# A change to a kernel

A Trainium2 kernel in raw Bass. Each change is traced through the code before it is run; then its result is given, and at the end why.

## The inputs

From the reference program:

~~~python
kernel_name = 'mk_flamingo_gated_d4_seqx_r8_b01a31'
~~~

The reference program's inputs, by name, type and shape:

~~~text
x: float32 [2, 512, 128]
ctx_768: float32 [2, 154, 96]
mask_1x1xSxS2_bk0: bool [1, 1, 512, 154]
g_xattn: float32 [4]
g_ffn: float32 [4]
L0_xattn_Wq: float32 [128, 1024]
L0_xattn_Wk: float32 [96, 1024]
L0_xattn_Wv: float32 [96, 1024]
L0_xattn_Wo: float32 [1024, 128]
L0_xattn_bo: float32 [128]
L0_ffn_weight: float32 [128, 128]
L0_ffn_bias: float32 [128]
L1_xattn_ln_gamma: float32 [128]
L1_xattn_ln_beta: float32 [128]
L1_xattn_Wq: float32 [128, 1024]
L1_xattn_Wkv: float32 [96, 2048]
L1_xattn_Wo: float32 [1024, 128]
L1_xattn_bo: float32 [128]
L1_ffn_sim_matrix: float32 [128, 16]
L1_ffn_gates: float32 [16]
L1_ffn_q_proj: float32 [16, 128, 64]
L1_ffn_k_proj: float32 [16, 128, 64]
L1_ffn_v_proj: float32 [16, 128, 64]
L1_ffn_o_proj: float32 [16, 64, 128]
L2_xattn_Wq: float32 [128, 128]
L2_xattn_Wk: float32 [128, 96]
L2_xattn_Wv: float32 [128, 96]
L2_xattn_Wo: float32 [128, 128]
L2_xattn_bo: float32 [128]
L2_ffn_shared_up: float32 [2, 64, 128]
L2_ffn_shared_down: float32 [2, 128, 64]
L2_ffn_routed_up: float32 [16, 64, 128]
L2_ffn_routed_down: float32 [16, 128, 64]
L2_ffn_router_w: float32 [16, 128]
L3_xattn_w_q: float32 [128, 128]
L3_xattn_b_q: float32 [128]
L3_xattn_w_k: float32 [96, 128]
L3_xattn_b_k: float32 [128]
L3_xattn_w_v: float32 [96, 128]
L3_xattn_b_v: float32 [128]
L3_xattn_w_o: float32 [128, 128]
L3_xattn_b_o: float32 [128]
L3_ffn_W_r: float32 [128, 128]
L3_ffn_W_k: float32 [128, 128]
L3_ffn_W_v: float32 [128, 128]
L3_ffn_mu_r: float32 [128]
L3_ffn_mu_k: float32 [128]
~~~

## The kernel

This version passes the check below. Parts that the changes do not touch are left out, as marked.

~~~python
import numpy as np
import concourse.bass as bass
from concourse import mybir
from concourse.alu_op_type import AluOpType as ALU
F32 = mybir.dt.float32
BF16 = mybir.dt.bfloat16
F16 = mybir.dt.float16
FP8 = mybir.dt.float8e4
U8 = mybir.dt.uint8
ACT = mybir.ActivationFunctionType
AX = mybir.AxisListType
P = 128
B, SEQ, C = 2, 512, 128
TILES = B * SEQ // P
TPB = SEQ // P
KEYS, KPAD = 154, 160
KREM = KPAD - P
CTX = 96
NE = 16
# ... lines 20 to 24 left out
UNITS = [h // 4 for h in HEADS]
UNIT0 = [TILES * sum(UNITS[:l]) for l in range(4)]
# ... lines 27 to 31 left out
    at = 0
# ... lines 33 to 53 left out
def build(nc, x, w128, w96, rows, mask, cf32, cbf, out):
    def sb(name, shape, dt=F32):
        return nc.alloc_sbuf_tensor(name, shape, dt)
# ... lines 57 to 60 left out
    X = sb("X", [P, TILES, C])
# ... lines 62 to 70 left out
    half = sb("half", [P, 1])
    G = [sb(f"G{s}", [P, B, 16, KEYS]) for s in range(2)]
    VOM = [sb(f"VOM{s}", [P, B, 16, C]) for s in range(2)]
    VOR = [sb(f"VOR{s}", [P, B, 4, C]) for s in range(2)]
    WOM = sb("WOM", [P, 5, 4 * C])
    KT = sb("KT", [P, 2, B, KPAD])
    VT = sb("VT", [P, 2, B, KPAD])
# ... lines 78 to 100 left out
    w8T = sb("w8T", [P, C], BF16)
    u16 = sb("u16", [P, 2, C], F16)
    ub = sb("ub", [P, 2, C])
# ... lines 104 to 110 stand in the diff
    T3 = sb("T3", [96, 2, SEQ], BF16)
    t3a = sb("t3a", [NE, SEQ])
    t3b = sb("t3b", [NE, SEQ], BF16)
    q1 = sb("q1", [64, SEQ])
    k1 = sb("k1", [64, SEQ])
    v1 = sb("v1", [P, TPB, 64])
# ... lines 117 to 122 left out
    bank = [psum[:, i, :] for i in range(8)]
    def w(name, n=None, off=0):
        at, size = W128[name]
        at += GROUP_SHIFT[max(i for i in range(4) if at >= GROUP_AT[i])]
        return w128_sb[:, at + off:at + off + (size if n is None else n)]
    def wc(name, n=None, off=0):
        at, size = W96[name]
        return w96_sb[0:CTX, at + off:at + off + (size if n is None else n)]
    at = W96["wk0"][0]
    ys, PC, PCT, ge = (w96_sb[:, at + i * 2 * SEQ:at + (i + 1) * 2 * SEQ].rearrange("p (s n) -> p s n", s=2) for i in range(4))
    def row(name):
        at, size = ROWS[name]
        return rows_sb[:, at:at + size]
    ident = cf_sb[:, 0:P]
# ... lines 137 to 147 left out
    names = ("warm_ready", "setup_pool", "mask_ready", "tgh_ready", "tg_ready", "botg_ready", "w8_step", "w8_ready",
             "kv_psum", "kt_sb", "vt_sb", "g_psum", "g_sb", "vo_psum", "vom_sb", "vor_sb", "wom_sb",
             "stats", "mvs", "ves", "rstds", "lnout", "fstats", "fmvs", "fves", "frstds", "flnout", "f0_upd", "f3_upd", "rwt_sb", "xt_psum", "xt_sb", "q_psum", "q_sb",
# ... lines 151 to 157 stand in the diff
    def ln_index(l, t, second=False):
        return [0, 8, 24, 32][l] + (2 * t + second if l == 1 else t)
    def dve_ln_stats(dve, n, src):
# ... lines 161 to 163 left out
    def pool_ln(pool, n):
        pool.wait_ge(S["mvs"], n + 1)
        pool.tensor_scalar(ve[:, n % 2, :], mv[:, n % 2, 1:2], LN_EPS, 1.0, ALU.add, ALU.mult).then_inc(S["ves"], 1)
        pool.wait_ge(S["ves"], n + 1)
        pool.tensor_tensor(rstd[:, n % 2, :], ve[:, n % 2, :], half[:, :], ALU.pow).then_inc(S["rstds"], 1)
    def dve_ln_apply(dve, n, src, dst):
        dve.wait_ge(S["rstds"], n + 1)
        dve.tensor_scalar(dst, src, mv[:, n % 2, 0:1], rstd[:, n % 2, :], ALU.subtract, ALU.mult).then_inc(S["lnout"], 1)
    def dve_f_stats(dve, l, t):
# ... lines 173 to 177 left out
        dve.bn_stats(st6f[:, n % 2, :], X[:, t, :]).then_inc(S["fstats"], 1)
        dve.wait_ge(S["fstats"], n + 1)
        dve.bn_aggr(mvf[:, n % 2, :], st6f[:, n % 2, :]).then_inc(S["fmvs"], 1)
    def pool_f_ln(pool, l, t):
        n = TILES * l + t
        pool.wait_ge(S["fmvs"], n + 1)
        pool.tensor_scalar(vef[:, n % 2, :], mvf[:, n % 2, 1:2], LN_EPS, 1.0, ALU.add, ALU.mult).then_inc(S["fves"], 1)
        pool.wait_ge(S["fves"], n + 1)
        pool.tensor_tensor(rstdf[:, n % 2, :], vef[:, n % 2, :], half[:, :], ALU.pow).then_inc(S["frstds"], 1)
    def dve_f_apply(dve, l, t):
# ... lines 188 to 194 left out
        dve.tensor_scalar(xf[:, n % 2, :], X[:, t, :], mvf[:, n % 2, 0:1], rstdf[:, n % 2, :], ALU.subtract, ALU.mult).then_inc(S["flnout"], 1)
    bank6_read = [(S["vom_sb"], 16)]
    def bank6(pe, sem_name, count):
        pe.wait_ge(*bank6_read[0])
        bank6_read[0] = (S[sem_name], count)
    KV0 = [0, 8, 16, 17, 18]
    WARM, WARM2 = 12, 2
    warm = sb("warm", [P, 512], BF16)
    HEAD2 = 8
    def pe_pre16(pe):
        def kv(n):
            l, blk = divmod(n, HEAD2)
# ... lines 207 to 214 left out
        for i in range(WARM):
            pe.matmul(bank[7][:, :], warm[:, 0:P], warm[:, :], start=True, stop=True)
        kv(0)
        for i in range(WARM2):
            pe.matmul(bank[7][:, :], warm[:, 0:P], warm[:, :], start=True, stop=True)
        for n in range(2 * HEAD2):
            l, blk = divmod(n, HEAD2)
            if l == 0 and blk % 4 == 0:
                pe.wait_ge(in_w0[blk // 4], 32)
            elif blk == 0:
# ... lines 225 to 228 left out
            for j in range(2):
                r = slice(64 * j, 64 * j + 64)
                mm = pe.matmul(bank[2 + j][:, 0:B * KEYS], w(f"wqT{l}", 128, 128 * blk)[r, :], KT[r, n % 2, :, 0:KEYS],
                               start=True, stop=True)
            mm.then_inc(S["g_psum"], 1)
# ... lines 234 to 245 left out
            for b in range(B):
                for j in range(2):
                    r = slice(64 * j, 64 * j + 64)
                    q = 32 * (2 * (blk % 2) + j)
                    mm = pe.matmul(bank[5 + 2 * j][q:q + 32, b * C:(b + 1) * C], VT[r, n % 2, b, P:KPAD],
                                   w(f"wo{l}", 128, 128 * blk)[r, :], start=True, stop=True)
            mm.then_inc(S["vo_psum"], 1)
# ... lines 253 to 278 left out
    def dve_setup(dve):
        dve.wait_ge(in_mask, 16)
        dve.tensor_scalar(maskb[:, :, :], mask_u8[:, :, :], -LOWEST, LOWEST, ALU.mult, ALU.add).then_inc(S["mask_ready"], 1)
# ... lines 282 to 286 left out
        dve.tensor_scalar(wt[2][:, 0:NE], sg[:, :], 1.0, None, ALU.add).then_inc(S["sg_1"], 1)
# ... lines 288 to 305 left out
        dve.tensor_tensor(w8T[:, :], wt[0][:, :], wt[1][:, :], ALU.add).then_inc(S["w8_ready"], 1)
# ... lines 307 to 335 left out
    def pe_pre1_unit(pe, l, k):
# ... lines 337 to 345 left out
        for j in range(4):
            mm = pe.matmul(bank[3][32 * j:32 * j + 32, 0:C], VT[:, n % 2, b, P:KPAD], WOM[:, WOM0[l] + g, j * C:(j + 1) * C], start=True, stop=True)
        mm.then_inc(S["vo_psum"], 1)
# ... lines 349 to 359 left out
    def pool_pre1_wo(pool):
        pool.wait_ge(in_w[3], 16)
        for l in (2, 3):
            hm = hm2 if l == 2 else hm3
            for g in range(UNITS[l]):
                last = pool.tensor_tensor(WOM[:, WOM0[l] + g, :].rearrange("p (h c) -> p h c", h=4),
# ... lines 366 to 368 left out
    def dve_pre1_kv(dve, l):
# ... lines 370 to 372 left out
        if l == 3:
            dve.tensor_scalar(VT[:, n % 2, :, :], vsrc, w("bv3"), None, ALU.add).then_inc(S["vt_sb"], 1)
        else:
            dve.tensor_copy(VT[:, n % 2, :, :], vsrc).then_inc(S["vt_sb"], 1)
    def pool_pre1_g(pool, l):
# ... lines 378 to 380 left out
        for b in range(B):
            last = pool.tensor_tensor(G[l % 2][:, b, 0:HEADS[l], :],
# ... lines 383 to 393 left out
    def pre1(eng, kind, b, i):
        part, l, k = PRE1[(b, i)]
        if kind == "pe" and i == START:
            eng.wait_ge(S["ys_ready"], (NE + 8) * b + NE)
# ... lines 398 to 411 left out
    def pe_scores(pe, l, t, g):
        u = UNIT0[l] + UNITS[l] * t + g
        a = TILES * l + t
        pe.wait_ge(S["exps"], u + 1)
        if g == 0:
            pe.wait_ge(S["q_sb"] if l >= 2 else S["xt_sb"], (a + 1) if l < 2 else (a - 2 * TILES + 1))
# ... lines 418 to 422 left out
        for i in range(2):
            dst = sview(u)[i][:, 0:2 * KEYS]
            h = 4 * g + 2 * i
            mm = pe.matmul(dst, lhs, G[l % 2][:, t // TPB, h:h + 2, :], start=True, stop=(l != 1))
            if l == 1:
                mm = pe.matmul(dst, identb, maskb[:, t % TPB, :].unsqueeze(1).to_broadcast([P, 2, KEYS]),
                               start=False, stop=True)
        mm.then_inc(S["scores"], 1)
    def dve_max(dve, l, t, g):
        u = UNIT0[l] + UNITS[l] * t + g
        dve.wait_ge(S["scores"], u + 1)
        dve.wait_ge(S["exps"], u + 1)
        last = dve.tensor_reduce((nmr if l == 1 else nm)[:, u % 2, :].rearrange("p (i h) -> p i h", i=2),
                                 psum[:, 2 * (u % 2):2 * (u % 2) + 2, 0:2 * KEYS].rearrange("p i (h k) -> p i h k", h=2), AX.X, ALU.max, negate=True)
        if l == 1:
            last.then_inc(S["rawmax"], 1)
            dve.wait_ge(S["rawmax"], u - UNIT0[1] + 1)
            last = dve.tensor_scalar(nm[:, u % 2, :], nmr[:, u % 2, :], MASKED_ROW, None, ALU.min)
        last.then_inc(S["negmax"], 1)
    def act_exp(act, l, t, g, half):
        u = UNIT0[l] + UNITS[l] * t + g
        if half == 0:
# ... lines 445 to 447 left out
        for j in (2 * half, 2 * half + 1):
            a = act.activation(E[:, u % 2, j, 0:KEYS], sview(u)[j // 2][:, (j % 2) * KEYS:(j % 2 + 1) * KEYS], ACT.Exp,
                               bias=nm[:, u % 2, j:j + 1], accum_out=rs[:, u % 2, j:j + 1])
        if half == 1:
            a.then_inc(S["exps"], 1)
    def dve_norm(dve, l, t, g):
        u = UNIT0[l] + UNITS[l] * t + g
        dve.wait_ge(S["exps"], u + 3)
# ... lines 456 to 458 left out
        r = rr[:, u % 2, :].unsqueeze(2)
        dve.tensor_tensor(NM[:, u % 2, :, :], E[:, u % 2, :, 0:P], r.to_broadcast([P, 4, P]), ALU.mult)
        dve.tensor_tensor(NR[:, u % 2, :, 0:KEYS - P], E[:, u % 2, :, P:KEYS], r.to_broadcast([P, 4, KEYS - P]), ALU.mult).then_inc(S["probs"], 1)
    def pe_turn(pe, l, t, g):
        u = UNIT0[l] + UNITS[l] * t + g
# ... lines 464 to 470 stand in the diff
    def act_pt(act, l, t, g):
        u = UNIT0[l] + UNITS[l] * t + g
        act.wait_ge(S["pt_psum"], u + 3)
        act.wait_ge(S["pv"], u + 1)
        act.activation(PT[:, u % 2, :, :], psum[:, 4:6, :].rearrange("p b q -> p (b q)")[:, 0:5 * P].rearrange("p (j q) -> p j q", j=5), ACT.Copy).then_inc(S["pt_sb"], 1)
    def pe_pv(pe, l, t, g):
        u = UNIT0[l] + UNITS[l] * t + g
# ... lines 478 to 485 left out
        pe.wait_ge(S["pt_sb"], u + 3)
# ... lines 487 to 492 left out
    def pool_xbias(pool, l, t):
# ... lines 494 to 497 left out
        pool.tensor_tensor(X[:, t, :], X[:, t, :], bo_tg[:, l, :], ALU.add).then_inc(S["xbias"], 1)
    def dve_xupd(dve, l, t):
        a = TILES * l + t
        dve.wait_ge(S["pv"], 2 + UNIT0[l] + UNITS[l] * (t + 1))
        dve.wait_ge(S["xbias"], a + 1)
        dve.scalar_tensor_tensor(X[:, t, :], bank[7][:, 0:C], tg[:, l:l + 1], X[:, t, :],
                                 ALU.mult, ALU.add).then_inc(S["xupd"], 1)
# ... lines 505 to 533 left out
    def pe_xT(pe, l, t):
# ... lines 535 to 538 left out
        pe.transpose(bank[6][:, 0:P], xn[:, t % 2, :], ident).then_inc(S["xt_psum"], 1)
    def act_xT(act, l, t):
        a = TILES * l + t
        act.wait_ge(S["xt_psum"], a + 3)
        if l < 2:
            if a >= 2:
                act.wait_ge(S["scores"], UNIT0[l] + UNITS[l] * t - UNITS[l] if t >= 1 else UNIT0[l] - UNITS[l - 1])
        elif a - 2 * TILES >= 2:
            act.wait_ge(S["q_psum"], a - 2 * TILES - 1)
        src = bank[6][:, 0:P]
        if l == 1:
            act.activation(xT[:, t % 2, :], src, ACT.Identity, bias=w("beta"), scale=w("gamma")).then_inc(S["xt_sb"], 1)
# ... lines 551 to 564 stand in the diff
    def act_q(act, l, t):
        if l < 2:
            return
        q = TILES * (l - 2) + t
        act.wait_ge(S["q_psum"], q + 1)
        if q >= 2:
            act.wait_ge(S["scores"], UNIT0[l] + UNITS[l] * (t - 1) if t >= 1 else UNIT0[l] - UNITS[l - 1])
        src = qbank(l, t)
        if l == 3:
            act.activation(qT[:, t % 2, :], src, ACT.Identity, bias=bq_s[:, :], scale=SCALE[l]).then_inc(S["q_sb"], 1)
        else:
            act.activation(qT[:, t % 2, :], src, ACT.Copy, scale=SCALE[l]).then_inc(S["q_sb"], 1)
    bq_s = sb("bq_s", [P, 1])
# ... lines 578 to 591 stand in the diff
                if kind == "act":
                    ((nothing, nothing, nothing, act_xT) if l == 1 else (nothing, nothing, act_xT, act_q))[p](eng, l, tile)
    def attention(layers, eng, kind, first, last):
        us = [(l, t, g) for l in layers for t in range(TILES) for g in range(UNITS[l])]
        n = len(us)
        per = UNITS[layers[0]]
        for i in range(first, n + last):
            if kind != "dve":
                prepare(eng, kind, layers, i)
                for at, l in enumerate(layers):
                    ahead(eng, kind, l, i - at * TILES * per)
                    gate(eng, kind, l, 0, i - at * TILES * per)
# ... lines 604 to 611 stand in the diff
                    pe_f3_v(eng, tile_at(3, i, 7))
                if 3 <= i < n + 3:
                    pe_pv(eng, *us[i - 3])
            if kind == "act":
                if 0 <= i < n:
# ... lines 617 to 624 stand in the diff
                if 4 <= i < n + 4 and us[i - 4][2] == per - 1:
                    dve_xupd(eng, *us[i - 4][0:2])
                prepare(eng, kind, layers, i)
                for at, l in enumerate(layers):
                    ahead(eng, kind, l, i - at * TILES * per)
                if 0 <= i < n:
                    dve_max(eng, *us[i])
                if 1 <= i < n + 1:
                    dve_norm(eng, *us[i - 1])
                for at, l in enumerate(layers):
                    gate(eng, kind, l, 0, i - at * TILES * per)
# ... lines 636 to 645 stand in the diff
        at = GATE[(l, b)]
        m = 2 * (l - 1) + b
        if i == at["norm"] and kind == "pool" and l == 1:
            pool_f1_norm(eng, b)
        if i == at["logits"] and kind == "pe":
            pe_logits(eng, l, b)
        if kind == "dve":
            for part, when in enumerate(at["a"]):
                if i == when and l == 1:
                    dve_gate1a(eng, b, part)
                elif i == when:
                    dve_gate2a(eng, b)
            for part, when in enumerate(at["b"]):
                if i == when and l == 1:
                    dve_gate1b(eng, b)
                elif i == when:
                    dve_gate2b(eng, b, part)
        if i == at["exp"] and kind == "act":
            (act_gate1 if l == 1 else act_gate2)(eng, b)
        if i == at["turn"]:
            if kind == "pe":
                pe_rwT(eng, m)
            if kind == "act":
                act_rwT(eng, m)
            if kind == "pool" and m != 2:
                pool_t3(eng, m)
        if i == at["place"] and kind == "dve":
            (dve_t3 if m == 2 else dve_t3_place)(eng, m)
# ... lines 674 to 676 left out
    def ahead(eng, kind, l, i):
        per = UNITS[l]
        def tile(at):
            return tile_at(l, i, at)
        if kind == "dve" and tile(0) is not None:
            dve_f_stats(eng, l, tile(0))
        if kind == "pool" and tile(0) is not None:
            pool_f_ln(eng, l, tile(0))
        if kind == "dve" and tile(1) is not None:
            dve_f_apply(eng, l, tile(1))
            if l == 0:
                dve_f0_fp8(eng, tile(1))
        turn = tile([5, 3, 2, 2][l])
        if kind == "pe" and turn is not None:
            (pe_f0_turn if l == 0 else pe_y)(eng, l, turn)
        if kind == "act" and turn is not None:
            (act_f0 if l == 0 else act_y)(eng, l, turn)
        if l == 0 and tile(6) is not None:
            if kind == "pe":
                pe_f0(eng, tile(6))
            if kind == "dve":
                dve_f0_out(eng, tile(6))
        if l == 1:
            sim_norm(eng, kind, i)
        if l == 3 and kind == "dve":
            if tile(8) is not None:
                dve_f3_out(eng, tile(8))
            if tile(6) is not None:
                dve_f3_square(eng, tile(6))
            if tile(3) is not None:
                dve_f3_mix(eng, tile(3))
        if l == 3 and kind == "pe" and tile(5) is not None:
            pe_f3_rk(eng, tile(5))
        if l == 3 and kind == "act" and tile(5) is not None:
            act_f3(eng, tile(5))
    def sim_norm(eng, kind, i):
        if kind == "dve" and i == 3:
            eng.wait_ge(in_w[2], 16)
            eng.tensor_tensor(wt[1][:, 0:NE], w("sim"), w("sim"), ALU.mult).then_inc(S["sim_sq"], 1)
            eng.memset(wt[0][:, :], 1.0).then_inc(S["sim_sq"], 1)
        if kind == "pe" and i == 4:
            eng.wait_ge(S["sim_sq"], 2)
            bank6(eng, "sim_ve", 1)
            eng.matmul(bank[6][:, 0:NE], wt[0][:, :], wt[1][:, 0:NE], start=True, stop=True).then_inc(S["sim_psum"], 1)
        if kind == "dve" and i == 4:
            eng.wait_ge(S["sim_psum"], 1)
            eng.memset(wt[3][:, 0:NE], -0.5)
            eng.tensor_scalar(wt[2][:, 0:NE], bank[6][:, 0:NE], 1e-24, None, ALU.max).then_inc(S["sim_ve"], 1)
        if kind == "pool" and i == 4:
            eng.wait_ge(S["sim_ve"], 1)
            eng.tensor_tensor(simN[:, :], wt[2][:, 0:NE], wt[3][:, 0:NE], ALU.pow).then_inc(S["sim_pw"], 1)
        if kind == "dve" and i == 6:
            eng.wait_ge(S["sim_pw"], 1)
            eng.tensor_tensor(simN[:, :], simN[:, :], w("sim"), ALU.mult).then_inc(S["sim_ready"], 1)
    def dve_f0_fp8(dve, t):
        dve.wait_ge(S["flnout"], t + 1)
        dve.tensor_copy(x8[:, t % 2, :], xf[:, t % 2, :], saturate=False).then_inc(S["f8"], 1)
# ... lines 734 to 737 left out
    def dve_f0_out(dve, t):
# ... lines 739 to 741 left out
        dve.tensor_tensor(ub[:, t % 2, :], u16[:, t % 2, :], row("ffn_bias"), ALU.add).then_inc(S["f0_b"], 1)
        dve.wait_ge(S["f0_b"], t + 1)
        dve.scalar_tensor_tensor(X[:, t, :], ub[:, t % 2, :], tg[:, 4:5], X[:, t, :], ALU.mult, ALU.add).then_inc(S["f0_upd"], 1)
# ... lines 745 to 760 left out
    def pe_y(pe, l, t):
# ... lines 762 to 764 left out
        pe.transpose(bank[6][:, 0:P], xf[:, t % 2, :], ident).then_inc(S["y_psum"], 1)
    def act_y(act, l, t):
# ... lines 767 to 769 left out
        act.activation(YT[:, b, 1 + i * P:1 + (i + 1) * P], bank[6][:, 0:P], ACT.Copy).then_inc(S["y_sb"], 1)
# ... lines 771 to 777 left out
    def pe_logits(pe, l, b):
# ... lines 779 to 783 left out
        bank6(pe, "gate", GATE_READ[m])
        for i in range(TPB):
            mm = pe.matmul(bank[6][:, i * NE:(i + 1) * NE], YT[:, b, 1 + i * P:1 + (i + 1) * P], weights, start=True, stop=True)
        mm.then_inc(S["lg_psum"], 1)
    GATE_READ = [1, 14, 28, 34]
    def pe_rwT(pe, m):
# ... lines 790 to 796 stand in the diff
        if m >= 1:
            act.wait_ge(S["t3_ready"], m)
# ... lines 799 to 803 left out
    def pool_t3(pool, m):
# ... lines 805 to 810 left out
        pool.tensor_tensor(t3a[:, :], t3c[:, :], t3h[:, :], ALU.subtract).then_inc(S["t3_pool"], 1)
# ... lines 812 to 814 left out
        pool.tensor_tensor(t3l[:, :], t3a[:, :], t3b[:, :], ALU.subtract).then_inc(S["t3_pool"], 1)
    def dve_t3_place(dve, m):
        dve.wait_ge(S["t3_pool"], 4 * [0, 1, 2, 2][m] + 4)
        if T3_READ[m]:
            dve.wait_ge(S["r_psum"], T3_READ[m])
# ... lines 820 to 822 left out
    def dve_t3(dve, m):
        dve.wait_ge(S["rwt_sb"], m + 1)
        dve.wait_ge(S["r_psum"], T3_READ[m])
# ... lines 826 to 828 left out
        dve.tensor_tensor(t3a[:, :], t3c[:, :], t3b[:, :], ALU.subtract).then_inc(S["t3_step"], 1)
# ... lines 830 to 833 left out
        dve.tensor_tensor(T3[64:64 + NE, m % 2, :], t3a[:, :], t3b[:, :], ALU.subtract).then_inc(S["t3_ready"], 1)
# ... lines 835 to 840 left out
    def gate_links(dve, at):
        step = [at]
        def link(ins):
            step[0] += 1
            ins.then_inc(S["gate"], 1)
            dve.wait_ge(S["gate"], step[0])
        return link
    def dve_gate1a(dve, b, part):
        link = gate_links(dve, 13 * b + (0, 3, 6)[part])
        lg, _, rp, fb, hard = (gt[i][:, :, :] for i in range(5))
        if part == 0:
# ... lines 852 to 857 left out
            link(dve.tensor_scalar(gt[6][:, :, :], lg, 0.0, None, ALU.max))
        if part == 1:
            for i in range(TPB):
                last = dve.max(m8[:, i, :], gt[0][:, i, :])
            link(last)
            link(dve.tensor_copy(mr[:, :, 0:2], m8[:, :, 0:2]))
            for i in range(TPB):
                last = dve.match_replace(gt[2][:, i, :], mr[:, i, :], gt[0][:, i, :], -3e38)
            link(last)
        if part == 2:
            link(dve.tensor_scalar(col[0][:, :, :], m8[:, :, 0:1], 0.0, None, ALU.is_le))
            link(dve.tensor_scalar(fb, rp, -1e38, None, ALU.is_lt))
            link(dve.tensor_tensor(rp, fb, col[0][:, :, :].to_broadcast([P, TPB, NE]), ALU.mult))
            link(dve.tensor_scalar(hard, lg, 0.0, None, ALU.is_gt))
            link(dve.tensor_tensor(fb, rp, hard, ALU.add))
    def dve_gate1b(dve, b):
        link = gate_links(dve, 13 * b + 11)
        ex, fb, wgt = (gt[i][:, :, :] for i in (1, 3, 5))
        dve.wait_ge(S["gate_act"], b + 1)
        link(dve.tensor_tensor(wgt, fb, ex, ALU.mult))
# ... lines 878 to 884 stand in the diff
    R1 = NE + 8
    def rbank(r):
        return bank[2 + r % 2]
    def pe_select(pe, r, sel, t3):
        pe.wait_ge(S["t3_ready"], t3)
        if r >= 2:
# ... lines 891 to 896 stand in the diff
                ahead(eng, kind, 1, 4 * TILES + 4 + e)
# ... lines 898 to 903 stand in the diff
        for e in range(NE):
            if e + 1 < NE:
                pe_select(pe, r0 + e + 1, sel1[:, e + 1, :], b + 1)
            if b == 0:
# ... lines 908 to 920 stand in the diff
            dve.wait_ge(S["r_psum"], r + 1)
            if NE * b + e >= 2:
                dve.wait_ge(S["qkv_psum"], NE * b + e - 1)
            dve.tensor_tensor(ys[:, e % 2, :], YT[:, b, 1:], rbank(r)[:, :], ALU.mult).then_inc(S["ys_ready"], 1)
            if b == 0:
# ... lines 926 to 942 stand in the diff
        pe.matmul(cbank(k)[:, i * P:(i + 1) * P], identb, causal, start=False, stop=True).then_inc(S["cs"], 1)
    def pe_f1_attn(pe, b):
        pre1(pe, "pe", b, START)
        pe_f1_scores(pe, b, 0)
        for i in range(TPB):
# ... lines 948 to 950 left out
            pe.wait_ge(S["cexp"], k + 1)
            if k >= 1:
                pe.wait_ge(S["ct_sb"], k)
            for j in range(i + 1):
                mm = pe.transpose(bank[1][:, j * P:(j + 1) * P], PC[:, k % 2, j * P:(j + 1) * P], ident)
            mm.then_inc(S["ct_psum"], 1)
            pre1(pe, "pe", b, i)
            pe.wait_ge(S["ct_sb"], k + 1)
            if k >= 1:
                pe.wait_ge(S["adup_ready"], k)
            for j in range(i + 1):
                mm = pe.matmul(bank[7][:, 0:64], PCT[:, k % 2, j * P:(j + 1) * P], v1[:, j, :], start=(j == 0), stop=(j == i))
            mm.then_inc(S["ca_psum"], 1)
# ... lines 964 to 967 left out
    def pe_f1_turn(pe, b, i):
        k = TPB * b + i
        pe.wait_ge(S["adup_ready"], k + 1)
        bank6(pe, "at_sb", k + 1)
        pe.transpose(bank[6][:, 0:P], adup[:, :, :], ident).then_inc(S["at_psum"], 1)
    def dve_f1_attn(dve, b):
        def tile_max(i):
            k = TPB * b + i
            dve.wait_ge(S["cs"], k + 1)
            dve.tensor_reduce(col[3][:, i, :], cbank(k)[:, 0:(i + 1) * P], AX.X, ALU.max, negate=True).then_inc(S["cmax"], 1)
        pre1(dve, "dve", b, START)
        tile_max(0)
        for i in range(TPB):
# ... lines 981 to 984 left out
            dve.wait_ge(S["cexp"], k + 1)
            dve.reciprocal(col[2][:, i, :], col[1][:, i, :]).then_inc(S["cr"], 1)
            dve.wait_ge(S["cr"], B + k + 1)
            dve.wait_ge(S["ca_psum"], k + 1)
            if k >= 1:
                dve.wait_ge(S["at_psum"], k)
            dve.tensor_scalar(adup[:, :, :], bank[7][:, 0:64].unsqueeze(1).to_broadcast([P, 2, 64]), col[2][:, i, :], None,
                              ALU.mult).then_inc(S["adup_ready"], 1)
        pre1(dve, "dve", b, END)
    def act_f1_attn(act, b):
        def tile_exp(i):
            k = TPB * b + i
            act.wait_ge(S["cmax"], k + 1)
            if k >= 2:
                act.wait_ge(S["ct_psum"], k - 1)
            act.activation(PC[:, k % 2, 0:(i + 1) * P], cbank(k)[:, 0:(i + 1) * P], ACT.Exp, bias=col[3][:, i, :],
                           accum_out=col[1][:, i, :]).then_inc(S["cexp"], 1)
# ... lines 1002 to 1004 left out
        act.wait_ge(S["qkv_psum"], NE * (b + 1))
        act.activation(q1[:, :], bank[4][0:64, :], ACT.Copy, scale=0.125).then_inc(S["q1_sb"], 1)
        pre1(act, "act", b, START)
        tile_exp(0)
        for i in range(TPB):
# ... lines 1010 to 1012 left out
            act.wait_ge(S["ct_psum"], k + 1)
            if k >= 2:
                act.wait_ge(S["ca_psum"], k - 1)
            act.activation(PCT[:, k % 2, 0:(i + 1) * P], bank[1][:, 0:(i + 1) * P], ACT.Copy).then_inc(S["ct_sb"], 1)
# ... lines 1017 to 1021 left out
    def pe_f1_out(pe, b):
# ... lines 1023 to 1026 left out
        for e in range(8):
            if e + 1 < 8:
                pe_select(pe, r0 + e + 1, sel2[:, e + 1, :], b + 1)
            pe.wait_ge(S["ys_ready"], r0 + e + 1)
            if e == 0 and b >= 1:
                pe.wait_ge(S["xupd"], XDONE["a1"] + b)
            for i in range(TPB):
                mm = pe.matmul(bank[5][:, i * C:(i + 1) * C], ys[:, e % 2, i * P:(i + 1) * P], w("o", 128, 128 * e),
                               start=(e == 0 and i == 0), stop=(e == 7), skip_group_check=True)
            mm.then_inc(S["o_psum"], 1)
    def dve_f1_out(dve, b):
        for e in range(8):
            r = R1 * b + NE + e
            dve.wait_ge(S["r_psum"], r + 1)
            if e == 0:
                dve.wait_ge(S["at_sb"], TPB * (b + 1))
# ... lines 1043 to 1048 stand in the diff
        dve.scalar_tensor_tensor(X[:, TPB * b:TPB * (b + 1), :], bank[src][:, :].rearrange("p (t c) -> p t c", t=TPB),
                                 tg[:, gate:gate + 1], X[:, TPB * b:TPB * (b + 1), :], ALU.mult, ALU.add).then_inc(S["xupd"], 1)
    def dve_gate2a(dve, b):
# ... lines 1052 to 1055 left out
        link(dve.tensor_reduce(col[0][:, :, 0], lgp, AX.X, ALU.max))
        link(dve.tensor_tensor(gt[0][:, :, :], lgp, col[0][:, :, :].to_broadcast([P, TPB, NE]), ALU.subtract))
    def dve_gate2b(dve, b, part):
        m = 2 + b
        link = gate_links(dve, 26 + 6 * b + (2, 4)[part])
        if part == 0:
            dve.wait_ge(S["gate_act"], m + 1)
            link(dve.tensor_reduce(col[1][:, :, 0], gt[1][:, :, :], AX.X, ALU.add))
            dve.reciprocal(col[2][:, :, :], col[1][:, :, :]).then_inc(S["cr"], 1)
            dve.wait_ge(S["cr"], 10 + b + 1)
            link(dve.tensor_tensor(gt[2][:, :, :], gt[1][:, :, :], col[2][:, :, :].to_broadcast([P, TPB, NE]), ALU.mult))
        if part == 1:
            for i in range(TPB):
                last = dve.max(m8[:, i, :], gt[2][:, i, :])
            link(last)
            link(dve.tensor_copy(mr[:, :, 0:4], m8[:, :, 0:4]))
            for i in range(TPB):
# ... lines 1073 to 1084 stand in the diff
            if n >= 2:
                pe.wait_ge(S["gelu_ready"], n - 1)
            pe.matmul(bank[n % 2][:, :], w("up", 128, 128 * k), YT[:, b, 1:], start=True, stop=True).then_inc(S["up_psum"], 1)
        def down(k):
            n = NUP * b + k
            if k == 0:
                pe.wait_ge(S["gelu_ready"], n + 1)
                if b >= 1:
                    pe.wait_ge(S["xupd"], XDONE["a2"] + b)
                src = ge[:, n % 2, :]
            else:
                pe.wait_ge(S["ys_ready"], R2 + 8 * b + k)
                src = ys[:, (8 * b + k - 1) % 2, :]
            for i in range(TPB):
                mm = pe.matmul(bank[5][:, i * C:(i + 1) * C], src[:, i * P:(i + 1) * P], w("down", 128, 128 * k),
# ... lines 1100 to 1112 stand in the diff
            act.wait_ge(S["up_psum"], n + 1)
            if n >= 2:
                p = n - 2
                if p % NUP == 0:
                    act.wait_ge(S["o_psum"], 16 + p + 1)
                else:
# ... lines 1119 to 1126 stand in the diff
            dve.wait_ge(S["gelu_ready"], NUP * b + k + 1)
            q = 8 * b + k - 1
            if q >= 2:
                dve.wait_ge(S["o_psum"], 16 + NUP * ((q - 2) // 8) + (q - 2) % 8 + 2)
# ... lines 1131 to 1136 stand in the diff
    def dve_f3_mix(dve, t):
        b, i = divmod(t, TPB)
        dve.wait_ge(S["y_sb"], 2 * TILES + t + 1)
        if t >= 2:
            dve.wait_ge(S["f3_rk"], t - 1)
        before, now = YT[:, b, i * P:(i + 1) * P], YT[:, b, 1 + i * P:1 + (i + 1) * P]
        dve.tensor_scalar(PC[:, t % 2, 0:C], before, omr[:, 0:1], None, ALU.mult)
        dve.tensor_scalar(PC[:, t % 2, C:2 * C], before, omr[:, 1:2], None, ALU.mult).then_inc(S["f3_a"], 1)
        dve.wait_ge(S["f3_a"], t + 1)
        dve.scalar_tensor_tensor(ys[:, t % 2, 0:C], now, w("muR"), PC[:, t % 2, 0:C], ALU.mult, ALU.add)
        dve.scalar_tensor_tensor(ys[:, t % 2, C:2 * C], now, w("muK"), PC[:, t % 2, C:2 * C], ALU.mult, ALU.add).then_inc(S["f3_b"], 1)
# ... lines 1148 to 1164 left out
    def pe_f3_v(pe, t):
# ... lines 1166 to 1170 left out
        pe.matmul(bank[7][:, C:2 * C], ge[:, t % 2, C:2 * C], w("wv"), start=(t + 2 >= TILES), stop=True,
                  skip_group_check=True).then_inc(S["f3_v"], 1)
    def dve_f3_out(dve, t):
        dve.wait_ge(S["f3_v"], t + 1)
        dve.scalar_tensor_tensor(PCT[:, t % 2, C:2 * C], PCT[:, t % 2, 0:C], 1.0, bank[7][:, C:2 * C], ALU.add, ALU.mult).then_inc(S["f3_u"], 1)
        dve.wait_ge(S["f3_u"], t + 1)
        dve.scalar_tensor_tensor(X[:, t, :], PCT[:, t % 2, C:2 * C], tgh[:, :], X[:, t, :], ALU.mult, ALU.add).then_inc(S["f3_upd"], 1)
    with nc.Block() as block:
        @block.sync
        def _(sp):
# ... lines 1181 to 1198 left out
            sp.dma_start(X[:, :, :], x.rearrange("b (t p) c -> p (b t) c", p=P)).then_inc(in_x, 16)
# ... lines 1200 to 1205 left out
            for upto in (TPB, TILES - 1, TILES):
                sp.wait_ge(S["f3_upd"], upto)
                sp.dma_start(out.rearrange("b (t p) c -> p (b t) c", p=P)[:, done:upto, :], X[:, done:upto, :]).then_inc(out_done, 16)
# ... lines 1209 to 1211 left out
        def _(pool):
            pool.memset(half[:, :], -0.5)
# ... lines 1214 to 1216 left out
            pool.memset(YT[:, :, 0:1], 0.0)
            pool.memset(mr[:, :, :], 3e38).then_inc(S["setup_pool"], 1)
            pool.wait_ge(S["setup_pool"], 1)
            attention([0, 1], pool, "pool", -4, 4)
# ... lines 1221 to 1230 stand in the diff
            act.dma_start(cf_sb[:, :], cf32).then_inc(in_c, 16)
            act.dma_start(mask_u8[:, :, :], mask.rearrange("(t p) k -> p t k", p=P)).then_inc(in_mask, 16)
            act.sem_inc(S["exps"], 2)
            act.sem_inc(S["pt_sb"], 2)
            act_pre16(act)
            act.wait_ge(S["setup_pool"], 1)
            attention([0, 1], act, "act", -4, 4)
# ... lines 1238 to 1248 stand in the diff
            dve.sem_inc(S["xupd"], 2)
            dve_pre16(dve)
            dve.wait_ge(S["setup_pool"], 1)
            attention([0, 1], dve, "dve", -2, 4)
            for b in range(B):
                dve_f1_ys(dve, b)
                if b == 0:
                    dve.wait_ge(in_w[3], 16)
                    dve.tensor_scalar(omr[:, 0:1], w("muR"), -1.0, 1.0, ALU.mult, ALU.add)
                    dve.tensor_scalar(omr[:, 1:2], w("muK"), -1.0, 1.0, ALU.mult, ALU.add)
                    dve.tensor_scalar(bq_s[:, :], w("bq3"), SCALE[3], None, ALU.mult)
# ... lines 1260 to 1269 stand in the diff
            pe.sem_inc(S["pv"], 2)
            pe.sem_inc(S["xt_psum"], 2)
            pe_pre16(pe)
            pe.wait_ge(in_c, 32)
            attention([0, 1], pe, "pe", -4, 4)
            for b in range(B):
# ... lines 1276 to 1285 stand in the diff
    up = np.concatenate([f("L2_ffn_shared_up"), f("L2_ffn_routed_up")]).reshape(18 * 64, C)
    down = np.concatenate([f("L2_ffn_shared_down"), f("L2_ffn_routed_down")]).transpose(0, 2, 1).reshape(18 * 64, C)
    colv = lambda k: f(k).reshape(P, 1)
    parts = {
# ... lines 1290 to 1293 left out
        "qk": np.concatenate([f("L1_ffn_q_proj"), f("L1_ffn_k_proj")], 2).transpose(1, 0, 2).reshape(C, -1),
# ... lines 1295 to 1300 left out
        "router": f("L2_ffn_router_w").T, "up": up.T,
        "down": down.reshape(9, 128, C).transpose(1, 0, 2).reshape(128, -1),
# ... lines 1303 to 1327 left out
    at = 2 * P + NE * P
# ... lines 1329 to 1342 left out
~~~

## The check

Each version is built for the chip and then run in the instruction-level simulator with its race detector on. The run must end, and the outputs must be finite and agree with the reference within bounds. A version can fail by a data race, a semaphore race, a deadlock, NaN or inf, wrong values, a read of memory that it has not written, or a refusal by the build. The simulator fills memory that was never written with NaN and refuses most reads of bytes that still belong to an earlier tile. The race detector takes semaphore waits and drains, with what follows from them, as order. Queue order serves between TensorE's matmuls and transposes, except in the row-tile case below; on another engine it does not order a compute instruction's write after an earlier compute instruction's read, whatever the distance. It also counts as data races, when nothing orders them, two engines on one PSUM bank and 32-partition quadrant, reads included; two matmuls from different row tiles of one tiling mode into one bank and quadrant; and two Pool instructions in which different Q7 cores both read or both write the same 16 partitions, the cores being counted from each operand's start partition. A wait on an engine's compute instruction covers its earlier compute instructions. Most reads of SBUF or PSUM bytes last written under another tensor's name are refused, padding included.

## Change 1, to the kernel above

~~~diff
--- before.py
+++ after.py
@@ -104,7 +104,8 @@
     YT = sb("YT", [P, B, 1 + SEQ])
     simN = sb("simN", [P, NE])
     sg = sb("sg", [P, NE])
-    gt = [sb(f"gt{i}", [P, TPB, NE]) for i in range(8)]
+    gt = [sb(f"gt{i}", [P, TPB, NE]) for i in range(7)]
+    RW = [sb(f"RW{i}", [P, TPB, NE]) for i in range(2)]
     m8 = sb("m8", [P, TPB, 8])
     mr = sb("mr", [P, TPB, 8])
     col = [sb(f"col{i}", [P, TPB, 1]) for i in range(4)]
@@ -151,7 +152,7 @@
              "scores", "rawmax", "negmax", "exps", "recips", "probs", "pt_psum", "pt_sb", "pv", "xbias", "xupd",
              "f8", "f8b", "f8t_psum", "f8t_sb", "f0_psum", "f0_16", "f0_b",
              "y_psum", "y_sb", "sq", "sqs", "rns", "lg_psum", "gate", "gate_act", "rw_ready", "rwt_psum", "t3_step", "t3_pool", "t3_ready",
-             "r_psum", "ys_ready", "qkv_psum", "qkv_sb", "q1_sb", "k1_sb", "cs", "cmax", "cexp", "cnorm", "ct_psum", "ct_sb", "ca_psum", "cr", "adup_ready",
+             "r_psum", "ys_ready", "qkv_psum", "v_psum", "v_mul", "v_sb", "q1_sb", "k1_sb", "cs", "cmax", "cexp", "cnorm", "ct_psum", "ct_sb", "ca_psum", "cr", "adup_ready",
              "at_psum", "at_sb", "o_psum", "sim_sq", "sim_psum", "sim_ve", "sim_pw", "sim_ready", "sg_e", "sg_1", "sg_ready",
              "up_psum", "gelu_ready", "f3_a", "f3_b", "f3_rk", "f3_th", "f3_relu", "f3_k2", "f3_v", "f3_u")
     S = {n: sem(n) for n in names}
@@ -464,7 +465,7 @@
         pe.wait_ge(S["probs"], u + 1)
         pe.wait_ge(S["pt_sb"], u + 2)
         if l == 2:
-            pe.wait_ge(S["q_sb"], min(t + 3, TILES))
+            pe.wait_ge(S["q_sb"], min(t + 4, TILES))
         for j in range(4):
             pe.transpose(bank[4][:, j * P:(j + 1) * P], NM[:, u % 2, j, :], ident)
         pe.transpose(bank[5][:, 0:P], NR[:, u % 2, :, :], ident).then_inc(S["pt_psum"], 1)
@@ -551,14 +552,14 @@
         else:
             act.activation(xT[:, t % 2, :], src, ACT.Copy).then_inc(S["xt_sb"], 1)
     def qbank(l, t):
-        return bank[5][:, P:2 * P] if l == 2 and t >= 1 else bank[6][:, 0:P]
+        return bank[5][:, P:2 * P] if l == 2 and t >= 2 else bank[6][:, 0:P]
     def pe_q(pe, l, t):
         if l < 2:
             return
         pe.wait_ge(S["xt_sb"], TILES * l + t + 1)
-        if l == 2 and t >= 1:
+        if l == 2 and t >= 2:
             pe.wait_ge(S["q_sb"], t)
-            pe.wait_ge(S["pt_sb"], UNIT0[2] + 2 + max(t - 3, 0))
+            pe.wait_ge(S["pt_sb"], UNIT0[2] + 2 + max(t - 4, 0))
         else:
             bank6(pe, "q_sb", TILES * (l - 2) + t + 1)
         pe.matmul(qbank(l, t), w(f"wq{l}"), xT[:, t % 2, :], start=True, stop=True).then_inc(S["q_psum"], 1)
@@ -578,14 +579,14 @@
     def prepare(eng, kind, layers, i):
         per = UNITS[layers[0]]
         for p in ([i % 4] if per == 4 else (3, 2, 1, 0)):
-            at, tile = divmod(i // 4 + 1 if per == 4 else i + 4 - p, TILES)
+            at, tile = divmod(i // 4 + 1 if per == 4 else i + 5 - p, TILES)
             if 0 <= at < len(layers):
                 l = layers[at]
                 if kind == "dve":
                     (dve_a_stats, dve_a_apply, dve_a_apply2, nothing)[p](eng, l, tile)
                 if kind == "pool" and p == 0:
                     pool_a(eng, l, tile)
-                if l == 2 and p == 3 and tile >= 1:
+                if l == 2 and p == 3 and tile >= 2:
                     continue
                 if kind == "pe":
                     ((nothing, nothing, nothing, pe_xT) if l == 1 else (nothing, nothing, pe_xT, pe_q))[p](eng, l, tile)
@@ -604,8 +605,8 @@
             if kind == "pe":
                 if 0 <= i < n:
                     pe_scores(eng, *us[i])
-                if layers == [2] and 1 <= i + 1 < TILES:
-                    pe_q(eng, 2, i + 1)
+                if layers == [2] and 2 <= i + 2 < TILES:
+                    pe_q(eng, 2, i + 2)
                 if 2 <= i < n + 2:
                     pe_turn(eng, *us[i - 2])
                 if 3 in layers and tile_at(3, i, 7) is not None:
@@ -617,8 +618,8 @@
                     act_exp(eng, *us[i], half=0)
                 if 2 <= i < n + 2:
                     act_pt(eng, *us[i - 2])
-                if layers == [2] and 1 <= i + 1 < TILES:
-                    act_q(eng, 2, i + 1)
+                if layers == [2] and 2 <= i + 2 < TILES:
+                    act_q(eng, 2, i + 2)
                 if 0 <= i < n:
                     act_exp(eng, *us[i], half=1)
             if kind == "dve":
@@ -636,10 +637,10 @@
     def nothing(eng, l, t):
         pass
     GATE = {1: (24, 26, 28), 2: (10, 11, 12)}
-    GATE = {(1, 0): dict(norm=22, logits=24, a=(24, 25, 26), exp=26, b=(28,), turn=30, place=33),
+    GATE = {(1, 0): dict(norm=22, logits=24, a=(24, 25, 26), exp=26, b=(28,), turn=31, place=34),
             (1, 1): dict(norm=0, logits=4, a=(4, 5, 6), exp=7, b=(9,), turn=11, place=15),
             (2, 0): dict(norm=0, logits=11, a=(11,), exp=12, b=(12, 12), turn=13, place=13),
-            (2, 1): dict(norm=0, logits=0, a=(0,), exp=1, b=(2, 3), turn=5, place=7)}
+            (2, 1): dict(norm=0, logits=0, a=(0,), exp=1, b=(3, 4), turn=6, place=8)}
     def gate(eng, kind, l, b, i):
         if (l, b) not in GATE:
             return
@@ -790,7 +791,7 @@
         pe.wait_ge(S["rw_ready"], m + 1)
         bank6(pe, "rwt_sb", m + 1)
         for i in range(TPB):
-            mm = pe.transpose(bank[6][0:NE, i * P:(i + 1) * P], gt[7][:, i, :], ident)
+            mm = pe.transpose(bank[6][0:NE, i * P:(i + 1) * P], RW[m % 2][:, i, :], ident)
         mm.then_inc(S["rwt_psum"], 1)
     def act_rwT(act, m):
         act.wait_ge(S["rwt_psum"], m + 1)
@@ -878,7 +879,7 @@
         link(dve.tensor_reduce(col[1][:, :, 0], wgt, AX.X, ALU.add))
         dve.reciprocal(col[2][:, :, :], col[1][:, :, :]).then_inc(S["cr"], 1)
         dve.wait_ge(S["cr"], b + 1)
-        dve.tensor_tensor(gt[7][:, :, :], wgt, col[2][:, :, :].to_broadcast([P, TPB, NE]), ALU.mult).then_inc(S["rw_ready"], 1)
+        dve.tensor_tensor(RW[b][:, :, :], wgt, col[2][:, :, :].to_broadcast([P, TPB, NE]), ALU.mult).then_inc(S["rw_ready"], 1)
     def act_gate1(act, b):
         act.wait_ge(S["gate"], 13 * b + 3)
         act.activation(gt[1][:, :, :], gt[6][:, :, :], ACT.Exp).then_inc(S["gate_act"], 1)
@@ -891,6 +892,12 @@
             pe.wait_ge(S["ys_ready"], r - 1)
         pe.matmul(rbank(r)[:, :], sel, T3[:, (t3 - 1) % 2, :], start=True, stop=True).then_inc(S["r_psum"], 1)
     A1_REST = 3
+    def first2(eng, kind, b, e):
+        if b == 1 and e in (5, 7, 9, 11):
+            prepare(eng, kind, [2], (e - 5) // 2 - 5)
+    def first3(eng, kind, b, k):
+        if b == 1 and k in (2, 4, 6, 7):
+            prepare(eng, kind, [3], (2, 4, 6, 7).index(k) - 4)
     def rest1(eng, kind):
         for e in range(NE):
             if e < A1_REST:
@@ -898,6 +905,31 @@
             gate(eng, kind, 1, 1, e)
             if kind == "pool" and e == A1_REST:
                 pool_pre1_wo(eng)
+    V_STEPS = (0, 1, 1, 2, 3)
+    def pe_f1_v(pe, b, i, half):
+        k = TPB * b + i
+        if k == 0:
+            pe.wait_ge(S["exps"], 2 + UNIT0[2])
+        elif i == 0:
+            pe.wait_ge(S["ct_sb"], TPB * b)
+            pe.wait_ge(S["cexp"], TPB * b)
+        if k:
+            pe.wait_ge(S["v_mul"], 2 * k - 1 + half)
+        pe.matmul(bank[half][:, :], YT[:, b, 1 + i * P:1 + (i + 1) * P], w("v", 512, 512 * half), start=True, stop=True).then_inc(S["v_psum"], 1)
+    def dve_f1_v(dve, b, i, part):
+        k = TPB * b + i
+        by_expert = PC.rearrange("p s n -> p (s n)").rearrange("p (e d) -> p e d", e=NE)
+        if part < 2:
+            dve.wait_ge(S["v_psum"], 2 * k + part + 1)
+            if b and i == 0:
+                dve.wait_ge(S["ct_psum"], TPB * b)
+                dve.wait_ge(S["ca_psum"], TPB * b)
+            experts = slice(8 * part, 8 * part + 8)
+            dve.tensor_tensor(by_expert[:, experts, :], bank[part].rearrange("p (e d) -> p e d", e=8),
+                              RW[b][:, i, experts].unsqueeze(2).to_broadcast([P, 8, 64]), ALU.mult).then_inc(S["v_mul"], 1)
+        else:
+            dve.wait_ge(S["v_mul"], 2 * k + 2)
+            dve.tensor_reduce(v1[:, i, :], by_expert.rearrange("p e d -> p d e"), AX.X, ALU.add).then_inc(S["v_sb"], 1)
     def pe_f1_qkv(pe, b):
         r0 = R1 * b
         pe_select(pe, r0, sel1[:, 0, :], b + 1)
@@ -908,13 +940,13 @@
                 if e < A1_REST:
                     ahead(pe, "pe", 1, 4 * TILES + 4 + e)
                 gate(pe, "pe", 1, 1, e)
+            first2(pe, "pe", b, e)
             pe.wait_ge(S["ys_ready"], r0 + e + 1)
             y = ys[:, e % 2, :]
-            pe.matmul(bank[4][:, :], w("qk", 128, 128 * e), y, start=(e == 0), stop=(e == NE - 1))
-            for i in range(TPB):
-                mm = pe.matmul(bank[5][:, i * 64:(i + 1) * 64], y[:, i * P:(i + 1) * P], w("v", 64, 64 * e),
-                               start=(e == 0 and i == 0), stop=(e == NE - 1), skip_group_check=True)
-            mm.then_inc(S["qkv_psum"], 1)
+            pe.matmul(bank[4][:, :], w("qk", 128, 128 * e), y, start=(e == 0), stop=(e == NE - 1)).then_inc(S["qkv_psum"], 1)
+            for half in range(2):
+                if e % TPB == V_STEPS[half]:
+                    pe_f1_v(pe, b, e // TPB, half)
     def dve_f1_ys(dve, b):
         for e in range(NE):
             r = R1 * b + e
@@ -926,17 +958,26 @@
                 if e < A1_REST:
                     ahead(dve, "dve", 1, 4 * TILES + 4 + e)
                 gate(dve, "dve", 1, 1, e)
+            first2(dve, "dve", b, e)
+            if b == 1 and e == 0:
+                dve_f1_done(dve, 0)
+            for part in range(3):
+                i, r = divmod(e - V_STEPS[2 + part], TPB)
+                if r == 0 and i >= 0:
+                    dve_f1_v(dve, b, i, part)
+        for part in range(3):
+            if V_STEPS[2 + part] >= TPB:
+                dve_f1_v(dve, b, TPB - 1, part)
         dve.wait_ge(S["qkv_psum"], NE * (b + 1))
         dve.wait_ge(S["q1_sb"], b + 1)
         dve.tensor_copy(k1[:, :], bank[4][64:128, :]).then_inc(S["k1_sb"], 1)
-        dve.tensor_copy(v1[:, :, :], bank[5][:, 0:TPB * 64].rearrange("p (t d) -> p t d", t=TPB)).then_inc(S["qkv_sb"], 1)
     def cbank(k):
         return bank[4 * (k % 2)]
     def pe_f1_scores(pe, b, i):
         k = TPB * b + i
         pe.wait_ge(S["k1_sb"], b + 1)
         if i == 1:
-            pe.wait_ge(S["qkv_sb"], b + 1)
+            pe.wait_ge(S["v_sb"], TPB * (b + 1))
         if k >= 2:
             pe.wait_ge(S["cexp"], k - 1)
         pe.matmul(cbank(k)[:, 0:(i + 1) * P], q1[:, i * P:(i + 1) * P], k1[:, 0:(i + 1) * P], start=True, stop=False)
@@ -1043,6 +1084,9 @@
             if e >= 2:
                 dve.wait_ge(S["o_psum"], 8 * b + e - 1)
             dve.tensor_tensor(ys[:, e % 2, :], aT[:, :], rbank(r)[:, :], ALU.mult).then_inc(S["ys_ready"], 1)
+        if b == 1:
+            dve_f1_done(dve, 1)
+    def dve_f1_done(dve, b):
         dve.wait_ge(S["o_psum"], 8 * (b + 1))
         dve_xupd_batch(dve, b, 5)
     def dve_xupd_batch(dve, b, gate, src=5):
@@ -1073,12 +1117,16 @@
                 last = dve.match_replace(gt[3][:, i, :], mr[:, i, :], gt[2][:, i, :], 0.0)
             last.then_inc(S["cnorm"], 1)
             dve.wait_ge(S["cnorm"], b + 1)
-            dve.tensor_tensor(gt[7][:, :, :], gt[2][:, :, :], gt[3][:, :, :], ALU.subtract).then_inc(S["rw_ready"], 1)
+            dve.tensor_tensor(RW[b][:, :, :], gt[2][:, :, :], gt[3][:, :, :], ALU.subtract).then_inc(S["rw_ready"], 1)
     def act_gate2(act, b):
         act.wait_ge(S["gate"], 26 + 6 * b + 2)
         act.activation(gt[1][:, :, :], gt[0][:, :, :], ACT.Exp).then_inc(S["gate_act"], 1)
     R2 = 2 * R1
     NUP = 9
+    def rest2(eng, kind):
+        for i in (TILES + 5, TILES + 6):
+            ahead(eng, kind, 2, i)
+            gate(eng, kind, 2, 0, i)
     def pe_f2(pe, b):
         def up(k):
             n = NUP * b + k
@@ -1100,13 +1148,21 @@
                                start=(k == 0 and i == 0), stop=(k == NUP - 1), skip_group_check=True)
             mm.then_inc(S["o_psum"], 1)
         up(0)
+        if b == 0:
+            up(1)
+            rest2(pe, "pe")
         for k in range(NUP):
             if k + 1 < NUP:
-                up(k + 1)
+                if b or k:
+                    up(k + 1)
+                if k == 0:
+                    down(0)
                 pe_select(pe, R2 + 8 * b + k, sel2[:, k, :], 2 + b + 1)
-            down(k)
+            if k:
+                down(k)
             if b == 0:
                 gate(pe, "pe", 2, 1, k)
+            first3(pe, "pe", b, k)
     def act_f2(act, b):
         for k in range(NUP):
             n = NUP * b + k
@@ -1119,8 +1175,13 @@
                     act.wait_ge(S["ys_ready"], R2 + 8 * (p // NUP) + p % NUP)
             act.activation(ge[:, n % 2, :], bank[n % 2][:, :], ACT.Gelu).then_inc(S["gelu_ready"], 1)
             if b == 0:
+                if k == 0:
+                    rest2(act, "act")
                 gate(act, "act", 2, 1, k)
+            first3(act, "act", b, k)
     def dve_f2(dve, b):
+        if b == 0:
+            rest2(dve, "dve")
         for k in range(1, NUP):
             r = R2 + 8 * b + k - 1
             dve.wait_ge(S["r_psum"], r + 1)
@@ -1131,6 +1192,7 @@
             dve.tensor_tensor(ys[:, q % 2, :], ge[:, (NUP * b + k) % 2, :], rbank(r)[:, :], ALU.mult).then_inc(S["ys_ready"], 1)
             if b == 0:
                 gate(dve, "dve", 2, 1, k - 1)
+            first3(dve, "dve", b, k - 1)
         dve.wait_ge(S["o_psum"], 16 + NUP * (b + 1))
         dve_xupd_batch(dve, b, 6)
     omr = sb("omr", [P, 2])
@@ -1221,10 +1283,15 @@
             rest1(pool, "pool")
             pool_pre1_g(pool, 2)
             pool_pre1_g(pool, 3)
-            attention([2], pool, "pool", -4, 7)
+            for e in range(NE):
+                first2(pool, "pool", 1, e)
+            attention([2], pool, "pool", -1, 5)
+            rest2(pool, "pool")
             for k in range(NUP):
                 gate(pool, "pool", 2, 1, k)
-            attention([3], pool, "pool", -4, 12)
+            for k in range(NUP):
+                first3(pool, "pool", 1, k)
+            attention([3], pool, "pool", 0, 12)
         @block.scalar
         def _(act):
             act.dma_start(rows_sb[:, :], rows.to_broadcast([P, NROWS])).then_inc(in_rows, 16)
@@ -1238,11 +1305,13 @@
             for b in range(B):
                 if b == 0:
                     rest1(act, "act")
+                for e in range(NE):
+                    first2(act, "act", b, e)
                 act_f1_attn(act, b)
-            attention([2], act, "act", -4, 7)
+            attention([2], act, "act", -1, 5)
             for b in range(B):
                 act_f2(act, b)
-            attention([3], act, "act", -4, 12)
+            attention([3], act, "act", 0, 12)
         @block.vector
         def _(dve):
             dve.memset(warm[:, :], 0.0).then_inc(S["warm_ready"], 1)
@@ -1260,10 +1329,10 @@
                 dve_f1_attn(dve, b)
                 dve_f1_out(dve, b)
             dve.memset(mr[:, :, :], -1.0)
-            attention([2], dve, "dve", -4, 7)
+            attention([2], dve, "dve", -1, 5)
             for b in range(B):
                 dve_f2(dve, b)
-            attention([3], dve, "dve", -4, 12)
+            attention([3], dve, "dve", 0, 12)
         @block.tensor
         def _(pe):
             pe.sem_inc(S["pt_psum"], 2)
@@ -1276,10 +1345,10 @@
                 pe_f1_qkv(pe, b)
                 pe_f1_attn(pe, b)
                 pe_f1_out(pe, b)
-            attention([2], pe, "pe", -4, 7)
+            attention([2], pe, "pe", -1, 5)
             for b in range(B):
                 pe_f2(pe, b)
-            attention([3], pe, "pe", -4, 12)
+            attention([3], pe, "pe", 0, 12)
 def layout(i):
     f = lambda k: np.asarray(i[k])
     w64 = lambda a: a.reshape(8, 128, a.shape[1]).transpose(1, 0, 2).reshape(128, -1)
~~~

### Trace

1. The hunks in the diff's order.
 - `gt` drops from 8 to 7 tiles and `RW` adds 2 of [P, 4, 16]. Net growth is one tile, 256 bytes a partition.
 - Semaphores: `qkv_sb` leaves; `v_psum`, `v_mul`, `v_sb` enter.
 - `pe_turn`, `qbank`, `pe_q`, `prepare` and `attention`: layer 2's queries run two units ahead, with tiles 2 to 7 in bank 5.
 - `GATE`: (1,0) gets turn=31, place=34; (2,1) gets b=(3, 4), turn=6, place=8.
 - `pe_rwT`, gate1b and gate2b use `RW`.
 - `first2`, `first3`, `rest2` move pieces of attention into the FFN loops.
 - `pe_f1_v`, `dve_f1_v` form v in banks 0 and 1, with `PC` as scratch.
 - `dve_f1_done` moves batch 0's update into batch 1's loop.
 - `pe_f2`, `act_f2`, `dve_f2` are reordered, and the attention ranges shrink.

2. RW names. Gate m writes `RW[b]`, with m = b for layer 1 and 2 + b for layer 2. `pe_rwT` reads `RW[m % 2]`: 0, 1, 0, 1. These agree. No printed line still uses `gt[7]`.

3. Queries two ahead. WOM's 5 groups and `KV0` fit UNITS 4, 4, 1, 4, so UNIT0 would be 0, 32, 64, 72. At unit i PE issues `pe_q(2, i + 2)` and then turn of unit i-2. Does the turn write bank 5 under a query not yet read? Turn t = i-2 waits for q_sb t+4 = i+2, that is tiles 0 to i+1. Tile i+2 is read by `act_q`, which ACT issues after `act_pt(i-2)`, and that waits for the turn. `pe_q(t)` waits for pt_sb UNIT0+2+(t-4), that is the read of unit t-5, the last turn before it. Order holds without a cycle.

4. Start of layer 2. `first2` runs i = -5, -4, -3, -2 at e = 5, 7, 9, 11. With `i + 5 - p`, tile 0 gets its stats at -5 and `pe_q` at -2. `attention([2], ..., -1, 5)` goes on with tile 1's q in bank 6, and tile 2 follows at i = 0. These are tiles 0 to 3, all of batch 0, whose update is now made at e = 0. The xupd count in `dve_a_stats` is left out and stays unjudged.

5. Does Pool reach `first2` in time? It stands after `pool_pre1_g(3)`, whose waits are left out, as is `PRE1`. Twelve parts (two kv, 2 + 8 units) fit the twelve keys, which would put layer 3's kv in batch 0. The printed lines show no cycle here.

6. The v path. PE half 0 runs at e%4 = 0 and half 1 at 1; DVE's parts run at 4i+1, 4i+2, 4i+3. Bank reuse: k = 1 waits for v_mul 1 (half 0) and 2 (half 1), exactly tile 0's two reads. At k = 4, ct_sb 4 and cexp 4 free banks 1 and 0. At k = 0, exps 2 + UNIT0[2] covers the last scores.

7. Is `PC` rewritten by part 0 of tile i+1 while tile i's reduce still reads it? DVE's queue order does not serve. The reduce is issued at e = 4i+3 and the ys of e = 4i+4 follows it. PE waits for that count in `pe.wait_ge(S["ys_ready"], r0 + e + 1)` before issuing half 0 of tile i+1, and DVE waits for its v_psum. A wait covers the earlier DVE instructions, so the read is ordered. At b = 1, the ct_psum and ca_psum waits cover PC and v1.

8. The moved update. At b = 1, e = 0, `ys[:, 0]` is written before `dve_f1_done` waits for o_psum 8. The r_psum wait for r = 24 names a matmul issued after all of `pe_f1_out(0)`, and the Trainium skill's tensor engine page says matmuls complete in program order, so the old ys readers are finished. Bank 5's next writer, `pe_f1_out(1)`, waits on xupd.

9. `rest2`. Attention of layer 2 now ends at i = 12, and `rest2` takes i = 13 and 14: gate (2,0) has turn=13 and place=13. PE does up(0), up(1), then this; ACT does gelu 0 first, needing only up_psum 1; DVE does it before k = 1. `dve_t3(2)` gets rwt_sb 3, and t3_ready becomes 3. `pe_select(48)` then passes. No cycle.

10. Gate (2,1), by the same hand run. PE calls `gate(pe, "pe", 2, 1, k)` with k = 0..8, ACT and Pool likewise. DVE calls `gate(dve, "dve", 2, 1, k - 1)` under `for k in range(1, NUP)`, with NUP = 9, so i = 0, 1, ..., 7. Are all DVE keys inside that? a = 0, b = 3 and 4: yes. place = 8: the test is `if i == at["place"] and kind == "dve"`, and i = 8 never comes. The old place=7 was met on the last trip.

11. Can another call place it? `attention` and `rest2` pass b = 0 to gate, and `rest1` passes layer 1. The rest of `dve_f2` is printed and has no further gate call; after the loop it waits for o_psum. So `dve_t3_place(3)` is never issued.

12. What depends on it? t3_ready counts one per gate: `act_rwT` waits for t3_ready m, and `pe_select` waits for its argument t3. In `pe_f2(1)`, `pe_select(pe, R2 + 8 * b + k, sel2[:, k, :], 2 + b + 1)` asks for 4. Gates 0, 1, 2 give 3. PE stops there after up(1) and down(0). DVE in `dve_f2(1)` waits for r_psum R2+9 from that very select. ACT soon waits for up_psum. Nothing else raises the count.

13. Gate (1,0): layer 1's index runs to 67 - 32 = 35, so place=34 is still met. `first3` at k = 2, 4, 6, 7 gives i = -4 to -1; DVE's k-1 reaches 7, so all four come.

14. Weighing. The queries, the v path and the moved update close on printed waits. The missing i = 8 is certain on every schedule: t3_ready stays at 3 and PE waits for 4 in batch 1 of layer 2's FFN. The forecast is a hang; a race inside unprinted lines is the lesser chance.

Verdict before the run: it deadlocks (chance of passing: 3 in 100).

### Result

The version deadlocked.

~~~text
DeadlockException: Deadlock detected!
simulate(): machine quiescent with 17 timeline(s) still parked — deadlock:
  core 0 I-1579: parked on SemWait { wait: SyncWait { sync_type: semaphore, id: 208, ant_name: Some("up_psum"), wait_mode: sem_ge_imm, wait_value: Some(12), wait_reg: None }, receive_overhead_ns: 4 }
  core 0 I-3854: parked on SemWait { wait: SyncWait { sync_type: semaphore, id: 180, ant_name: Some("r_psum"), wait_mode: sem_ge_imm, wait_value: Some(57), wait_reg: None }, receive_overhead_ns: 11 }
  core 0 I-411: parked on SemWait { wait: SyncWait { sync_type: semaphore, id: 133, ant_name: Some("mvs"), wait_mode: sem_ge_imm, wait_value: Some(33), wait_reg: None }, receive_overhead_ns: 35 }
[cut]
~~~

## Trying a fix

Step 10 found it: place=8 of gate (2,1) lies past the last i = 7 of DVE. The message's r_psum 57 is R2 + 9, the count of PE's select stuck at t3_ready 3; up_psum 12 is n = 11, and mvs 33 is layer 3's tile 0. The rest is cut.

~~~diff
--- before.py
+++ after.py
@@ -641,5 +641,5 @@
             (1, 1): dict(norm=0, logits=4, a=(4, 5, 6), exp=7, b=(9,), turn=11, place=15),
             (2, 0): dict(norm=0, logits=11, a=(11,), exp=12, b=(12, 12), turn=13, place=13),
-            (2, 1): dict(norm=0, logits=0, a=(0,), exp=1, b=(3, 4), turn=6, place=8)}
+            (2, 1): dict(norm=0, logits=0, a=(0,), exp=1, b=(3, 4), turn=6, place=7)}
     def gate(eng, kind, l, b, i):
         if (l, b) not in GATE:
~~~

DVE meets i = 7 at k = 8, after issuing its last ys. PE, ACT and Pool take turn=6 without needing anything later from DVE, so the placement closes no cycle and t3_ready reaches 4. No buffer or semaphore is added. The main risk is batch 1, which has not run yet: first3 may meet a left-out xupd wait in dve_a_stats, or a race may show. That leaves a pass likely, though not sure. Chance of passing: 80 in 100.

The patched version passed the check.

The run confirms that the patch cures the hang and that batch 1 of layer 2's FFN ends; the patched version was not run on a chip. It keeps `b=(3, 4)` and `turn=6`, and gives up one index between turn and placement. A gate call with index 8 after the loop of `dve_f2`, in batch 0 only, would be another place; it was not run. The forecast's "batch 1, which has not run yet" is too strong: PE had already issued its `up(1)`.

## Why change 1 failed

The deciding rule comes from the code: a gate part runs only at an index that its engine's own loop reaches. The passing kernel had the same loop and the same equality test, protected by `place=7`, which the last trip met.

A chip would hang too: the increment is absent from the program, and the Trainium skill's page on debugging hangs names unsatisfiable semaphore waits as a cause. Not run there.

The trace in hindsight. Steps 10 to 12 hold and decided the case. The parks settle that layer 2's attention, `first2` and `rest2` do not hang, so the doubt in step 5 about Pool closes. The patched version's pass settles the xupd count that step 4 left unjudged, and finds no race in the v path or in the update moved to batch 1. Step 12's one increment per gate rested partly on the left-out body of `dve_t3_place`; the pass agrees with it. No second fault showed.

To carry over. When a schedule table's step numbers are moved, check each entry against the index range that each engine's own loop passes: here DVE counts `k - 1` from 0 to 7 while PE, ACT and Pool count to 8, and a missed step drops an increment silently.
